# A change to a kernel

A Trainium2 kernel in raw Bass. Each change is traced through the code before it is run; then its result is given, and at the end why.

## The inputs

From the reference program:

~~~python
kernel_name = 'mk_audio_tower_d2_tok_audfeat768_r4_24239d'
~~~

The reference program's inputs, by name, type and shape:

~~~text
x: float32 [4, 64, 750]
L0_tok_w_t3: float32 [1, 4, 3]
L0_tok_b_t3: float32 [1]
L0_tok_w_c3: float32 [1, 4, 3]
L0_tok_b_c3: float32 [1]
L0_tok_w_t5: float32 [1, 4, 5]
L0_tok_b_t5: float32 [1]
L0_tok_w_c5: float32 [1, 4, 5]
L0_tok_b_c5: float32 [1]
L0_tok_w_t7: float32 [1, 4, 7]
L0_tok_b_t7: float32 [1]
L0_tok_w_c7: float32 [1, 4, 7]
L0_tok_b_c7: float32 [1]
L0_attn_Wq: float32 [192, 192]
L0_attn_Wk: float32 [192, 192]
L0_attn_Wv: float32 [192, 192]
L0_attn_Wo: float32 [192, 192]
L0_ffn_norm_w: float32 [192]
L0_ffn_router_w: float32 [8, 192]
L0_ffn_gate_w: float32 [8, 384, 192]
L0_ffn_up_w: float32 [8, 384, 192]
L0_ffn_down_w: float32 [8, 192, 384]
L1_attn_wq: float32 [192, 768]
L1_attn_wk: float32 [192, 768]
L1_attn_wv: float32 [192, 768]
L1_attn_wproj: float32 [768, 192]
L1_attn_bproj: float32 [192]
L1_attn_rk_v: float32 [30, 64]
L1_attn_rk_h: float32 [30, 64]
L1_attn_rv_v: float32 [30, 64]
L1_attn_rv_h: float32 [30, 64]
L1_ffn_Ws: float32 [192, 8]
L1_ffn_bs: float32 [8]
L1_ffn_W1: float32 [8, 192, 768]
L1_ffn_b1: float32 [8, 768]
L1_ffn_W2: float32 [8, 768, 192]
L1_ffn_b2: float32 [8, 192]
~~~

## The kernel

This version passes the check below. Parts that the changes do not touch are left out, as marked.

~~~python
import itertools
import numpy as np
import concourse.bass as bass
from concourse import mybir
from contextlib import ExitStack
F32 = mybir.dt.float32
F32R = mybir.dt.float32r
I32 = mybir.dt.int32
U32 = mybir.dt.uint32
ALU = mybir.AluOpType
ACT = mybir.ActivationFunctionType
AX = mybir.AxisListType
B, D, L = 4, 64, 750
KS = (3, 5, 7)
E = len(KS) * D
# ... lines 16 to 72 left out
        self.eng, self.sem, self.n = eng, sem, 0
# ... lines 74 to 88 left out
NE, SLOT = 8, 128
BEHIND = 5
BELOW = 23424
def token_mixer_and_attention(nc, keep, A, h, ident, W4, st, w1, wr, row):
    ctx = ExitStack()
    with ctx:
        def sb(name, shape, dt=F32):
            return ctx.enter_context(nc.sbuf_tensor(name, shape, dt))
        def sem(name):
            return keep.enter_context(nc.semaphore(name))
# ... lines 99 to 172 left out
        s_w1, s_wh = [sem(f"s_w1_{e}") for e in range(NE)], sem("s_wh")
# ... lines 174 to 211 left out
        def _(pool):
# ... lines 213 to 239 left out
            for j in range(3):
                pool.wait_ge(s_w4hi, j + 1)
                pool.tensor_tensor(w4[:, j, 1, :], raw[:, j, 0, :], w4[:, j, 0, :].bitcast(F32), ALU.subtract
                                   ).then_inc(s_w4lo, 1)
                pool.wait_ge(s_w4lo, 2 * j + 1)
                pool.tensor_tensor(w4[0:64, j, 3, :], raw[0:64, j, 1, :], w4[0:64, j, 2, :].bitcast(F32), ALU.subtract
# ... lines 246 to 398 left out
        def _(act):
# ... lines 400 to 433 left out
            def round_weights(e):
# ... lines 435 to 437 left out
                nc.scalar.activation(w1[0:64, e, 2, :], w1[0:64, e, 3, :].bitcast(F32), ACT.Copy).then_inc(s_wh, 1)
# ... lines 439 to 483 left out
        def _(dve):
# ... lines 485 to 488 left out
            def rest_of_weights(e, part):
                dve.wait_ge(s_wh, (e - BEHIND) % NE + 1)
                if part == 0:
                    v.tensor_tensor(w1[:, e, 1, :], w1[:, e, 1, :].bitcast(F32), w1[:, e, 0, :].bitcast(F32),
                                    ALU.subtract)
                else:
                    v.tensor_tensor(w1[0:64, e, 3, :], w1[0:64, e, 3, :].bitcast(F32), w1[0:64, e, 2, :].bitcast(F32),
                                    ALU.subtract)
# ... lines 497 to 532 left out
            link(v.tensor_tensor(rtc[:, 0, :], rtc[:, 0, :], bm[0:D, 0, :], ALU.subtract))
# ... lines 534 to 554 left out
            link(v.tensor_tensor(ag, hg, mg.unsqueeze(2).broadcast_to([P, NT, 3]), ALU.subtract))
# ... lines 556 to 584 left out
            rest_of_weights(5, 0)
# ... lines 586 to 594 left out
            rest_of_weights(5, 1)
            for b in range(B):
# ... lines 597 to 605 left out
                rest_of_weights(one, 0)
                rest_of_weights(one, 1)
                if two is not None:
                    rest_of_weights(two, 0)
# ... lines 610 to 614 left out
                if two is not None:
                    rest_of_weights(two, 1)
# ... lines 617 to 626 left out
                    dve.wait_ge(s_yt, t - 1)
                link(v.reciprocal(rden[:, t % 2, :], ps[t % 2][0:P, E:E + H0]))
                v.tensor_tensor(yn[:, t % 2, :].rearrange("p (h e) -> p h e", e=FEAT),
                                ps[t % 2][0:P, 0:E].rearrange("p (h e) -> p h e", e=FEAT),
                                rden[:, t % 2, :].unsqueeze(2).broadcast_to([P, H0, FEAT]), ALU.mult).then_inc(s_yn, 1)
                if t >= 2:
                    residual(t - 2)
                if t >= 4:
                    statistics(t - 4)
            residual(NT - 2)
            residual(NT - 1)
            for t in range(NT - 4, NT):
                statistics(t)
            dve.wait_ge(s_one, NT)
SLOT_BITS = SLOT.bit_length() - 1
# ... lines 642 to 648 stand in the diff
FIRST = ((0, 0), (0, 1), (1, 0), (2, 2), (2, 3))
ROUNDED_FIRST = ((0, 0), (1, 0), (2, 2), (0, 1), (2, 3))
BHI, BLO = 64, 65
NTOK = NT * P
ROW_PARTS = (slice(0, 112), slice(112, P))
class Moe:
    def __init__(self, name, top, width, gated):
        self.name, self.top, self.width, self.gated = name, top, width, gated
        self.tiles = (NT * P * top - NE) // SLOT + NE
        self.turns = (self.tiles - 2) // RING
        self.rest = self.tiles - RING * self.turns
        assert 2 <= self.rest
        self.cols = 2 * width if gated else width
        self.kc = width // 128
        self.wide = E if gated else 2 * E
# ... lines 664 to 670 left out
def moe(nc, keep, A, h, ident, cfg, out, st=None, w1=None, wr=None, row=None, room=None, share=None, Y=None,
# ... lines 672 to 674 left out
    with ctx:
        def sb(n, shape, dt=F32):
            return ctx.enter_context(nc.sbuf_tensor(f"{name}_{n}", shape, dt))
        def sem(n):
            return keep.enter_context(nc.semaphore(f"{name}_{n}"))
# ... lines 680 to 737 left out
        part = None if cfg.gated else sb("part", [P, PARTS, NT], BF16)
        prob = None if cfg.gated else sb("prob", [128, S])
        tile0 = None if cfg.gated else sb("tile0", [P, top, NT, S], BF16)
        with ExitStack() as first:
            xnT = first.enter_context(nc.sbuf_tensor(f"{name}_xnT", [96, 2 * GROUP, 2, P], F32))
            lgT = first.enter_context(nc.sbuf_tensor(f"{name}_lgT", [128, NT // GROUP, P], F32))
            bias_hi, bias_lo = (None if cfg.gated else first.enter_context(
                nc.sbuf_tensor(f"{name}_bias_{x}", [NE, cfg.cols], F32R)) for x in ("hi", "lo"))
        with ExitStack() as early:
            def table(n, shape, dt):
                return early.enter_context(nc.sbuf_tensor(f"{name}_{n}", shape, dt))
# ... lines 749 to 753 left out
        with ExitStack() as early:
            tileP = None if cfg.gated else early.enter_context(
                nc.sbuf_tensor(f"{name}_tileP", [P, NT, PARTS, S], BF16))
# ... lines 757 to 776 left out
        s_w1 = {} if cfg.gated else {e: sem(f"w1_{e}") for e in range(LOADED, NE)}
        s_wb, s_wh, s_wl, s_xo = (None if cfg.gated else sem(k) for k in ("wb", "wh", "wl", "xo"))
# ... lines 779 to 781 left out
        s_part, s_prob, s_b2, s_hr, s_wbr = (None if cfg.gated else sem(k) for k in ("part", "prob", "b2", "hr", "wbr"))
# ... lines 783 to 785 left out
        def _(sp):
            if not cfg.gated:
                sp.dma_start(wr[:], A[f"{name}_wr"]).then_inc(s_r, 16)
                sp.dma_start(row[:], A[f"{name}_row"].partition_broadcast(P)).then_inc(s_r, 16)
                sp.dma_start(bias_lo[:].bitcast(F32), A[f"{name}_b1"]).then_inc(s_wb, 16)
                for e in range(LOADED, NE):
# ... lines 792 to 807 left out
            if not cfg.gated:
                sp.wait_ge(s_wb, 18)
                for row_, part in ((BHI, bias_hi), (BLO, bias_lo)):
                    sp.dma_start(w1[row_:row_ + 1, :, 3, :].bitcast(F32), part[:].bitcast(F32)).then_inc(s_wbr, 16)
# ... lines 812 to 874 left out
                        pool.wait_ge(s_hr, RING * i + (j + 1))
                    n = RING * i + j
                    gather(j, take[:, n + RING:n + RING + 1])
                    pool.wait_ge(s_y, n + 2)
                    scatter(j, give[:, n:n + 1])
            for j in range(rest):
                n = RING * turns + j
                pool.wait_ge(s_y, n + 2)
                scatter(j, give[:, n:n + 1])
            for j in range(RING):
                pool.wait_ge(s_in[j], 16 * (turns + 1))
                pool.wait_ge(s_st[j], 16 * (turns + 1 + (j < rest)))
        @block.tensor
        def _(pe):
            def keep_running(n):
# ... lines 890 to 896 stand in the diff
                    if t >= GROUP:
                        pe.wait_ge(s_rc, t - GROUP + 1)
                    for k in range(2):
                        last = nc.tensor.transpose(psG[t % 2][0:96, t // 2 % 2, k * P:(k + 1) * P],
                                                   xn[:, t, 96 * k:96 * k + 96], ident[0:P, 0:P])
                    last.then_inc(s_rt, 1)
            def logits(g):
                pe.wait_ge(s_rc, GROUP * g + GROUP)
                if g == 0 and not cfg.gated:
                    pe.wait_ge(s_r, 32)
                if g >= 2:
                    pe.wait_ge(s_lc, g - 1)
                for k in range(2):
                    for z in range(GROUP):
                        last = nc.tensor.matmul((psY, psX)[g % 2][32 * z:32 * z + 32, 0:P], wr[:, k, :],
# ... lines 912 to 939 left out
                            keep_running(ahead_of["sums"])
                        pe.wait_ge(s_b, (k * NT + t) // LANES + 1)
                    if k == 0 and cfg.gated:
                        pe.wait_ge(s_wt, t + 1)
                    last = nc.tensor.matmul(psY[:, 0:2 * S], lane1[:, k, t, :],
                                            tile1[:, k, t, :, :].rearrange("p n s -> p (n s)"),
                                            start=(k == 0 and t == 0), stop=(k == top - 1 and t == NT - 1))
            last.then_inc(s_rank, 1)
            def to_columns(buf):
                nc.tensor.transpose(psX[:, 0:SLOT], xg[:, buf, 0:128], ident[:])
                last = nc.tensor.transpose(psX[0:64, SLOT:2 * SLOT], xg[:, buf, 128:E], ident[:])
                last.then_inc(s_xt, 1)
            def first_products(buf, e, order=FIRST):
                half = cfg.cols // 2
# ... lines 954 to 960 stand in the diff
                        last = nc.tensor.matmul(psG[buf][:, g, 0:half], tokens,
                                                w1[0:rows_, bass.ds(e, 1), k, g * half:(g + 1) * half].rearrange(
                                                    "d o f -> d (o f)"),
                                                start=(x == 0), stop=(x == len(FIRST) - 1))
                    last.then_inc(s_gu, 1)
            def probabilities():
                pe.wait_ge(s_part, 1)
                for t in range(NT):
                    last = nc.tensor.matmul(psY[:, 256:256 + PARTS * S], lane1[:, 0, t, :],
                                            tileP[:, t, :, :].rearrange("p n s -> p (n s)"),
                                            start=(t == 0), stop=(t == NT - 1))
                last.then_inc(s_prob, 1)
            for j in range(2):
                keep_running(ahead_of["second" if j else "gather"])
# ... lines 975 to 987 left out
            else:
                pe.wait_ge(s_wbr, 32)
                pe.wait_ge(s_wh, NE - LOADED)
# ... lines 991 to 1026 left out
        def _(act):
# ... lines 1028 to 1042 left out
            def round_weights(e):
# ... lines 1044 to 1046 left out
                nc.scalar.activation(w1[0:64, e, 2, :], w1[0:64, e, 3, :].bitcast(F32), ACT.Copy).then_inc(s_wh, 1)
# ... lines 1048 to 1067 left out
            if not cfg.gated:
                act.wait_ge(s_wb, 16)
                nc.scalar.activation(bias_hi[:], bias_lo[:].bitcast(F32), ACT.Copy).then_inc(s_wb, 1)
# ... lines 1071 to 1073 left out
            if not cfg.gated:
                for e in range(LOADED, NE):
# ... lines 1076 to 1093 left out
                        act.wait_ge(s_h, RING * i + (j + 1))
                        nc.scalar.activation(act_g[:], psG[j % 2][:, 0, 0:384], ACT.Silu).then_inc(s_sg, 1)
                    else:
                        act.wait_ge(s_gu, 2 * RING * i + (2 * j + 2))
                        act.wait_ge(s_ht, RING * i + (j + 1))
                        nc.scalar.activation(hid[:].rearrange("p (a f) -> p a f", a=2), psG[j % 2][:, :, 0:384],
                                             ACT.Gelu).then_inc(s_h, 1)
                    if j < ahead:
                        act.wait_ge(s_xt, RING * i + (j + 3))
                        columns(j % 2)
            for i in range(turns):
                turn(i, RING, RING)
            turn(turns, rest, rest - 2)
        @block.vector
        def _(dve):
# ... lines 1109 to 1115 stand in the diff
                                       w1[0:64, e, 2, :].bitcast(F32), ALU.mult, ALU.subtract).then_inc(s_wl, 1)
            def rest_of_tokens(i, j):
                dve.wait_ge(s_xh, RING * i + (j + 1))
                v.tensor_tensor(xT[:, j % 2, 1, :], psX[:, 0:SLOT], xT[:, j % 2, 0, :].bitcast(F32), ALU.subtract)
                v.tensor_tensor(xT[64:128, j % 2, 2, :], psX[0:64, SLOT:2 * SLOT],
                                xT[0:64, j % 2, 2, :].bitcast(F32), ALU.subtract).then_inc(s_xc, 1)
                if not cfg.gated:
                    v.tensor_copy(hres[:, j % RING, :], xg[:, j % RING, E:2 * E]).then_inc(s_hr, 1)
            def normalise(t):
                v.tensor_scalar(n[:, t, :], h[:, t, :], mv[:, t, 0:1], rstd[:, t:t + 1], ALU.subtract,
                                ALU.mult).then_inc(s_n, 1)
            if cfg.gated:
                for t in range(NT):
                    v.bn_aggr(mv[:, t, :], st[:, t, :]).then_inc(s_v, 1)
                link.n += NT
# ... lines 1131 to 1143 left out
                        dve.wait_ge(s_na, t // 2 + 1)
                    else:
                        dve.wait_ge(s_n, t // 2 + 1)
                    v.scalar_tensor_tensor(xn[:, t, :], n[:, t, :], msq[:, t:t + 1], row[:], ALU.mult,
                                           ALU.mult).then_inc(s_xn, 1)
                    if t % 2 == 0 and t + 3 < NT:
                        normalise(t + 3)
            else:
                def spread(b):
                    v.tensor_scalar(rstd[:, b * CH:(b + 1) * CH], mv[:, b * CH:(b + 1) * CH, 1], EPS, None, ALU.add
                                    ).then_inc(s_ln, 1)
                spread(B - 1)
                for b in range(B):
                    if b == B - 1:
                        dve.wait_ge(s_sd, 1)
# ... lines 1159 to 1164 stand in the diff
            for bank, lo, hi in ((psH[0:P, 0], 0, 4 * GROUP), (psY[0:P], 4 * GROUP, NT)):
                lps = bank[:, 0:32 * (hi - lo)].rearrange("p (t x) -> p t x", x=32)[:, :, 0:NE]
                if cfg.gated:
                    link(v.tensor_copy(lg[:, lo:hi, :], lps))
                else:
                    link(v.tensor_tensor(lg[:, lo:hi, :], lps, row[:].unsqueeze(1).broadcast_to([P, hi - lo, NE]),
                                         ALU.add))
            link(v.tensor_reduce(lm[:], lg[:], AX.X, ALU.max))
            v.tensor_tensor(lg[:], lg[:], lm[:].unsqueeze(2).broadcast_to([P, NT, NE]), ALU.subtract).then_inc(s_ls, 1)
            def divided():
                link(v.tensor_reduce(lm[:], lg[:], AX.X, ALU.add))
                link(v.reciprocal(lm[:], lm[:]))
                for k in range(top):
                    link(v.tensor_tensor(pe_[:, k, :], pe_[:, k, :], lm[:], ALU.mult))
            dve.wait_ge(s_ex, 1)
            pr = lg
            dve.wait_ge(s_z, 2)
            for k in range(top):
                link(v.tensor_reduce(pe_[:, k, :], pr[:], AX.X, ALU.max))
                link(v.tensor_tensor(tmp[:], pr[:], pe_[:, k, :].unsqueeze(2).broadcast_to([P, NT, NE]), ALU.is_equal))
                link(v.scalar_tensor_tensor(tmp[:].rearrange("p t e -> p (t e)"), tmp[:].rearrange("p t e -> p (t e)"),
                                            -float(NE), iotx[:].rearrange("p t e -> p (t e)"), ALU.mult, ALU.add))
                link(v.tensor_reduce(idx[:], tmp[:], AX.X, ALU.min))
                link(v.tensor_tensor(oh[:, k, :, :], tmp[:], idx[:].unsqueeze(2).broadcast_to([P, NT, NE]),
                                     ALU.is_equal))
                if k + 1 < top:
                    link(v.scalar_tensor_tensor(left[:].rearrange("p t e -> p (t e)"),
                                                oh[:, k, :, :].rearrange("p t e -> p (t e)"), -2.0,
                                                lg[:].rearrange("p t e -> p (t e)"), ALU.mult, ALU.add))
                    pr = left
            if top == 2:
# ... lines 1196 to 1202 stand in the diff
            link(v.tensor_tensor_scan(inc[:].rearrange(flat), ones[:], tot[:].rearrange(flat), 0.0, ALU.mult, ALU.add))
            link(v.tensor_tensor(exc[:], inc[:], tot[:], ALU.subtract))
            link(v.tensor_tensor(cnt[:], inc[:, :, NT - 1], exc[:, :, 0], ALU.subtract))
            link(v.tensor_tensor(big[:], cnt[:].unsqueeze(2).broadcast_to([128, NE, NT]),
                                 iot128[:].unsqueeze(1).broadcast_to([128, NE, NT]), ALU.is_gt))
            link(v.tensor_reduce(nt_[:], big[:], AX.X, ALU.add))
            link(v.tensor_tensor_scan(cum[:], ones[:, 0:NE], nt_[:], 0.0, ALU.mult, ALU.add))
            link(v.tensor_tensor(cnt[:], cum[:], nt_[:], ALU.subtract))
            link(v.scalar_tensor_tensor(cnt[:], cnt[:], float(SLOT), exc[:, :, 0], ALU.mult, ALU.subtract))
            link(v.tensor_tensor(exc[:], exc[:], cnt[:].unsqueeze(2).broadcast_to([128, NE, NT]), ALU.add))
            link(v.tensor_tensor(pos, exc[0:P].rearrange("p e t -> p t e"),
                                 psG[0][0:P, 0, 0:NT * NE].rearrange("p (t e) -> p t e", e=NE), ALU.add))
            for k in range(top):
                link(v.tensor_tensor(tmp[:], pos, oh[:, k], ALU.mult))
# ... lines 1217 to 1260 left out
            link(v.tensor_tensor(who[:, 1, :], who[:, 1, :], padrow[:], ALU.mult))
            link(v.tensor_tensor(who[:, 0, :], who[:, 0, :], who[:, 1, :], ALU.add))
            link(v.tensor_scalar(who[:, 0, :], who[:, 0, :], -1.0, None, ALU.add))
            v.tensor_copy(give[:], who[:, 0, :]).then_inc(s_pos, 1)
            def normal_added(b):
                at_ = slice(b * CH, (b + 1) * CH)
                v.tensor_tensor(h[:, at_, :], h[:, at_, :], n[:, at_, :], ALU.add)
            if cfg.gated:
                owners()
                normal_added(0)
                normal_added(1)
                rest_of_tokens(0, 0)
                normal_added(2)
                rest_of_tokens(0, 1)
# ... lines 1275 to 1284 stand in the diff
                        link(v.tensor_tensor(lm[:], pe_[:, 0, :] if x == 0 else lm[:], part[:, x, :], ALU.subtract))
                dve.wait_ge(s_wbr, 32)
                v.tensor_tensor(tileP[:], tile0[:, 0].unsqueeze(2).broadcast_to([P, NT, PARTS, S]),
# ... lines 1288 to 1294 stand in the diff
            v.sem_inc(s_h, 1)
            v.sem_inc(s_hc, 1)
            v.sem_inc(s_y, 1)
            def gated_hidden(i, j):
                dve.wait_ge(s_gu, 2 * RING * i + (2 * j + 2))
                dve.wait_ge(s_sg, RING * i + (j + 1))
                dve.wait_ge(s_ht, RING * i + (j + 1))
                v.tensor_tensor(hid[:], act_g[:], psG[j % 2][:, 1, 0:384], ALU.mult).then_inc(s_h, 1)
            def hidden_columns(i, j):
                dve.wait_ge(s_ht, RING * i + (j + 2))
                dve.wait_ge(s_c, RING * i + (j + 1))
                v.tensor_copy(hidT[:].rearrange("p (a f) -> p a f", a=nH), psH[:, :, 0:384]).then_inc(s_hc, 1)
            def turn(i, count, ahead):
                for j in range(count):
                    if j < ahead - (count < RING):
# ... lines 1310 to 1341 left out
def moe_inputs(f):
# ... lines 1343 to 1348 left out
    return {
# ... lines 1350 to 1355 left out
        "m1_w1": t(f["L1_ffn_W1"].transpose(1, 0, 2)),
# ... lines 1357 to 1361 left out
HG = 6
AHEAD = 8
QLO = 2
# ... lines 1365 to 1415 left out
    oh[NVG, 0] = oh[RH - 64 + GRID, 0] = 1
    oh[ONE - 64] = 1
    out["oh"] = oh
    ohv = oh.copy()
    ohv[ONE - 64] = 0
    ohv[DEN - 64] = 1
    out["ohT"] = np.ascontiguousarray(ohv.T.reshape(CH, P, 64).transpose(1, 0, 2))
    t = np.ascontiguousarray
    for k in "qkv":
        out["w" + k] = f["L1_attn_w" + k]
    out["wp"] = t(f["L1_attn_wproj"].reshape(NH // 2, 128, E).transpose(1, 0, 2))
    out["bp"] = f["L1_attn_bproj"]
    return {"a1_" + k: v for k, v in out.items()}
class Room:
# ... lines 1430 to 1440 stand in the diff
        turning = sb("turning", [128, GRID * NVG])
        vhi, vlo = sb("vhi", [P, CH, HG, 128], F32R), sb("vlo", [P, CH, HG, HD], F32R)
        hn = sb("hn", [128, 3, L + 2], F32R)
        with ExitStack() as early:
            by_column = early.enter_context(nc.sbuf_tensor("a1_by_column", [128, NPR, L], F32))
        PT = sb("PT", [P, 2, 2 * HP])
        Phi, Plo = sb("Phi", [P, 2, 2 * HP], F32R), sb("Plo", [P, 2, 2 * HP], F32R)
        nb = outs[0:P].rearrange("p a l -> p (a l)")[:, 0:CH * E].rearrange("p (c e) -> p c e", e=E)
        rdb = qhi[:].bitcast(F32)[:, 0:NPR, :]
        dcol = sb("dcol", [L // 10, HG, 10])
        oh = pairs[64:128, NPR - 1, 0:L]
        ohT = PT[:, 1, 0:CH * 64].rearrange("p (c d) -> p c d", d=64)
        st = PT[:, 0, 0:6 * NT].rearrange("p (t s) -> p t s", s=6)
        rstd = sb("rstd", [P, NT])
# ... lines 1455 to 1463 left out
                                                               for b in range(2)] + [[tokens(later[1], k) for k in range(2)]]
        self.all = (wq, wkv, wp, rqv, rqh, rv, bp, qhi, qlo, khi, klo, work, pairs, outs, turning, vhi, vlo, hn, PT, Phi, Plo, nb, rdb, dcol, oh, ohT, st, rstd, mv_, mean, nmx, mrow, by_column)
def window_attention(nc, keep, A, h, ident, W4, room, share, Y0, s_back, mv1, rstd1, w11, X1):
    ctx = ExitStack()
    with ctx:
        def sem(n):
            return keep.enter_context(nc.semaphore(f"a1_{n}"))
        (wq, wkv, wp, rqv, rqh, rv, bp, qhi, qlo, khi, klo, work, pairs, outs, turning, vhi, vlo, hn, PT, Phi, Plo, nb, rdb, dcol, oh, ohT, st, rstd, mv_, mean, nmx, mrow, by_column) = room.all
        psS = [ctx.enter_context(nc.psum_tensor(f"a1_S{i}", [128, 2, 512], F32)) for i in range(2)]
        psM = ctx.enter_context(nc.psum_tensor("a1_M", [128, 2, 512], F32))
        psO = ctx.enter_context(nc.psum_tensor("a1_O", [128, 2, 512], F32))
        s_bpw, s_turning = sem("bpw"), sem("turning")
        s_bp = sem("bp")
        s_wkv, s_wq, s_wp = sem("wkv"), sem("wq"), sem("wp")
# ... lines 1478 to 1484 stand in the diff
            "columns_rounded": 3,
            "columns_ready": 3,
            "k_product": 12,
            "khi_ready": 12,
            "klo_ready": 12,
            "q_product": 12,
            "pairs_ready": 12,
            "work_ready": 12,
            "v_product": 12,
            "vhi_ready": 12,
            "vlo_ready": 12,
            "table_product": 2 * NTS,
            "table_rows_act": 2 * NTS,
            "table_rows_dve": 2 * NTS,
# ... lines 1499 to 1505 left out
            "scores_ready": 72,
# ... lines 1507 to 1526 left out
        def waiter(eng, i):
            def wait(name, k):
                eng.wait_ge(sg[name], i * PER[name] + k)
            return wait
# ... lines 1531 to 1534 left out
        def _(sp):
# ... lines 1536 to 1552 left out
            def turn(i, last_batch):
                wait = waiter(sp, i)
                for half in range(2):
                    def max_row(u):
                        wait("max_row", u + 1)
                        sp.dma_start(qhi[ONE:ONE + 1, u % HG, :].bitcast(F32),
# ... lines 1559 to 1566 left out
                        sp.dma_start(rdens[two, 0:1].rearrange("h s -> s h"), dcol[L // 10 - 1:L // 10, two, 9],
                                     allow_slow_non_contiguous=True).then_inc(s_dw, 16)
                        sp.wait_ge(s_dw, (2 * i + half) * (32 * NPR) + 32 * (pr + 1))
                        for par in range(2):
                            sp.dma_start(rdb[64 * par:64 * par + 64, pr, 0:L],
                                         rdens[2 * pr + par, 0:L].partition_broadcast(64)).then_inc(s_db, 16)
                    u0 = half * HG
                    max_row(u0)
                    max_row(u0 + 1)
                    wait("row_scores", u0 * CH + AHEAD)
                    if not (half and last_batch):
                        load_keys_and_queries(1 - half)
                    sp.dma_start(wp[:], A["a1_wp"][:, half * NPR:(half + 1) * NPR]).then_inc(s_wp, 16)
                    if half and last_batch:
                        wait("k_product", 12)
# ... lines 1582 to 1588 stand in the diff
                        if u + 2 < u0 + HG:
                            max_row(u + 2)
                        wait("out_dve", u + 1)
                        sp.dma_start(dens[u % HG:u % HG + 1, 0:HP], work[DEN:DEN + 1, u % HG, 0:HP]).then_inc(s_dr, 16)
                        wait("out_act", u + 1)
                        sp.dma_start(dens[u % HG:u % HG + 1, HP:L], work[DEN:DEN + 1, u % HG, HP:L]
                                     ).then_inc(s_dr, 16)
                        if u % 2:
                            inverse(u % HG // 2)
                        if half and last_batch and u - u0 < B - 1:
                            waiter(sp, B - 2)("h_updated", 12)
                            b = u - u0
                            for ps in ROW_PARTS:
                                sp.dma_start(X1[b * L:(b + 1) * L, E:2 * E].rearrange("(c p) e -> p c e", p=P)[ps],
                                             h[ps, b * CH:(b + 1) * CH, :]).then_inc(s_next, 16)
                    if half == 0:
                        load_values(i, 1)
                    elif not last_batch:
# ... lines 1607 to 1613 left out
        def _(pool):
            for u in range(HG):
                pool.memset(klo[64:128, u].bitcast(F32), 0.0)
            for u in range(QLO):
                pool.memset(qlo[64:128, u].bitcast(F32), 0.0)
# ... lines 1619 to 1625 left out
            def queries_rest(i, half):
                wait = waiter(pool, i)
                for u in range(half * HG, half * HG + HG):
                    wait("qhi_ready", u + 1)
                    if u % HG >= QLO:
                        wait("scores_ready", (u - QLO + 1) * CH)
                    pool.tensor_tensor(qlo[0:ONE, u % HG % QLO, :], work[0:ONE, u % HG, 0:L],
                                       qhi[0:ONE, u % HG, :].bitcast(F32), ALU.subtract
# ... lines 1634 to 1651 left out
                    pool.sem_inc(s_turning, 1)
                    pool.tensor_copy(to[:, pr, :, 0:GRID], rows[:, pr, 0:FULL, :])
                    pool.tensor_copy(to[:, pr, :, GRID:NVG], last_row[:, pr])
                    last = pool.tensor_copy(by_column[:, pr, full:L - 1].rearrange("p (b a) -> p b a", a=GRID),
                                            rows[:, pr, FULL:GRID, :])
                last.then_inc(sg["pairs_turned"], 1)
            for i in range(B - 1):
                queries_rest(i, 0)
                turn_pairs(i, 0)
                divide(i, 0)
                queries_rest(i, 1)
                turn_pairs(i, 1)
                divide(i, 1)
            queries_rest(B - 1, 0)
# ... lines 1666 to 1671 stand in the diff
            if turned:
                lo = NVG * min(g, FULL) + (NVG - 1) * max(g - FULL, 0)
                return by_column[:, :, lo:lo + n]
            return pairs[:, :, g:g + GRID * (n - 1) + 1:GRID]
        def group_tokens(view, side, g, n):
            lo = g * (GRID if side == "v" else NVG)
            return view[:, :, lo:lo + n]
        def grid_rows(view, first, gs, n):
            lo = first + GRID * gs[0]
            return view[:, :, lo:lo + n * len(gs)].rearrange("p h (g n) -> p h g n", n=n)
        def grid_columns(view, first, gs, n):
            return view[:, :, first:first + GRID * n].rearrange("p h (n g) -> p h n g", g=GRID)[
                :, :, :, gs[0]:gs[0] + len(gs)]
        def relative_rows(eng, wait, half, par, copy, done):
            for m, (side, runs) in enumerate(TABLE_SETS):
# ... lines 1687 to 1702 left out
        def _(pe):
# ... lines 1704 to 1742 left out
            def fill(i, half, x, last_batch):
# ... lines 1744 to 1748 left out
                elif not last_batch:
# ... lines 1750 to 1840 left out
            def row_scores(wait, u, c, bank):
                for a in range(2):
                    last = nc.tensor.matmul(bank[0:P, a, 0:376], qhi[0:ONE, u % HG, c * P:(c + 1) * P],
                                            khi[0:ONE, u % HG, a * 374:a * 374 + 376], start=True, stop=True)
# ... lines 1845 to 1917 left out
            def words(i, half, last_batch):
                wait = waiter(pe, i)
                u0 = half * HG
                def scores(u, c):
# ... lines 1922 to 1928 left out
                    q1, q2 = qhi[:, u % HG, :], qlo[:, u % HG % QLO, :]
                    for x, (kk, qq) in enumerate(((khi, q1), (khi, q2), (klo, q1))):
# ... lines 1931 to 1933 left out
                    last.then_inc(sg["scores_ready"], 1)
# ... lines 1935 to 1956 left out
                for x in range(HG * CH):
                    if x > first:
                        fill(i, half, x, last_batch)
# ... lines 1960 to 1968 left out
                    elif x == first:
                        wait("max_row", u0 + HG)
                        fill(i, half, x, last_batch)
# ... lines 1972 to 1976 left out
            def turn(i, last_batch):
                words(i, 0, last_batch)
# ... lines 1979 to 1983 left out
                words(i, 1, last_batch)
                if last_batch:
# ... lines 1986 to 2012 left out
            pe.wait_ge(s_w, 16 * 3)
            pe.wait_ge(s_oz, 1)
            query_tables(None, 0, 0, False, 12)
            boundary(None, (0, 0))
            pe.wait_ge(s_og, 1)
            for i in range(B - 1):
                turn(i, False)
            turn(B - 1, True)
        @block.scalar
        def _(act):
            act.wait_ge(s_ln, 1)
            nc.scalar.activation(rstd[:, 0:CH], rstd[:, 0:CH], ACT.Sqrt).then_inc(s_sd, 1)
            act.wait_ge(s_oh, 32)
            for hh in range(HG):
# ... lines 2027 to 2034 stand in the diff
            def copy_tokens(i, g):
                wait = waiter(act, i)
                wait("tokens_turned", g + 1)
                at = slice(2 * g * P, 2 * (g + 1) * P)
                if g == 0:
                    nc.scalar.activation(hn[:, 0, L:L + 1], psM[:, 0, 0:1], ACT.Copy)
                    nc.scalar.activation(hn[0:64, 2, L:L + 1], psM[0:64, 0, 2 * P:2 * P + 1], ACT.Copy)
                nc.scalar.activation(hn[:, 0, at], psM[:, g % 2, 0:2 * P], ACT.Copy)
                nc.scalar.activation(hn[0:64, 2, at], psM[0:64, g % 2, 2 * P:4 * P], ACT.Copy
                                     ).then_inc(sg["columns_rounded"], 1)
            def keys_part(i, half, n):
                waiter(act, i)("k_product", half * 6 + n + 1)
                pr, a = n // 2, n % 2
                for par in range(2):
                    last = nc.scalar.activation(khi[0:64, 2 * pr + par, a * HALF:(a + 1) * HALF],
# ... lines 2050 to 2060 left out
            def fill(i, half, x, last_batch):
# ... lines 2062 to 2066 left out
                elif not last_batch:
# ... lines 2068 to 2085 left out
            def boundary(old, new):
# ... lines 2087 to 2102 left out
                for x in range(HG):
                    nc.scalar.activation(qhi[0:ONE, x, :], work[0:ONE, x, 0:L], ACT.Copy
# ... lines 2105 to 2117 left out
            def words(i, half, last_batch):
# ... lines 2119 to 2135 left out
                def turn_sums(u, part):
                    by_column = turning[RH:128, :].rearrange("p (b a) -> p b a", a=NVG)
                    by_row = work[RH:128, u % HG, 0:GRID * GRID].rearrange("p (a b) -> p b a", b=GRID)
                    if part == 0:
                        wait("out_dve", u + 1)
                        wait("out_act", u + 1)
                        if u > u0:
                            wait("sums_back", half * (HG - 1) + u - u0)
                        nc.scalar.activation(by_column[:, 0:14, 0:GRID], by_row[:, 0:14, :], ACT.Copy)
                        return
                    nc.scalar.activation(by_column[:, 14:GRID, 0:GRID], by_row[:, 14:GRID, :], ACT.Copy)
                    nc.scalar.activation(by_column[:, 0:FULL + 1, GRID], work[RH:128, u % HG, GRID * GRID:L], ACT.Copy
                                         ).then_inc(sg["sums_turned"], 1)
                for x in range(HG * CH):
                    u, c = divmod(u0 * CH + x, CH)
# ... lines 2151 to 2157 stand in the diff
                        wait("values_added", wd - 1)
                    for to in (Phi, PT):
                        last = nc.scalar.activation(to[:, wd % 2, :].rearrange("p (a l) -> p a l", a=2),
                                                    psS[wd % 2][0:P, :, 0:HP], ACT.Exp, scale=SCALE)
                    last.then_inc(sg["exp_ready"], 1)
                    if c == 0 and u > u0:
                        output(u - 1)
                    if c in (2, 3) and u > u0:
                        turn_sums(u - 1, c - 2)
                fill(i, half, HG * CH - 1, last_batch)
                output(u0 + HG - 1)
            def turn(i, last_batch):
                words(i, 0, last_batch)
                keys_part(i, 1, 4)
                keys_part(i, 1, 5)
                value_tables(i, 0)
                boundary((i, 0), (i, 1))
                words(i, 1, last_batch)
                if last_batch:
                    act.wait_ge(s_ln, 3)
                    value_tables(i, 1)
# ... lines 2179 to 2184 stand in the diff
                    queries_part(i + 1, 0, 3)
                    keys_part(i + 1, 0, 4)
                    keys_part(i + 1, 0, 5)
                    value_tables(i, 1)
                    boundary((i, 1), (i + 1, 0))
            copy_tokens(0, 0)
            copy_tokens(0, 1)
            copy_tokens(0, 2)
            for n in range(4):
                keys_part(0, 0, n)
            for n in range(6):
                queries_part(0, 0, n)
                if n:
                    work_rows(0, 0, n - 1)
# ... lines 2199 to 2206 left out
        def _(dve):
# ... lines 2208 to 2240 left out
            def normalise(i, c):
                t = i * CH + c
                v.tensor_scalar(nb[:, c, :], h[:, bass.ds(t, 1), :].rearrange("p o e -> p (o e)"),
                                mean[:, bass.ds(t, 1)], rstd[:, bass.ds(t, 1)], ALU.subtract,
                                ALU.mult).then_inc(sg["tokens_normal"], 1)
            def split_tokens(i, g):
                waiter(dve, i)("columns_rounded", g + 1)
                at = slice(2 * g * P, 2 * (g + 1) * P)
                if g == 0:
                    v.tensor_tensor(hn[:, 1, L:L + 1], psM[:, 0, 0:1], hn[:, 0, L:L + 1].bitcast(F32), ALU.subtract)
                    v.tensor_tensor(hn[64:128, 2, L:L + 1], psM[0:64, 0, 2 * P:2 * P + 1],
                                    hn[0:64, 2, L:L + 1].bitcast(F32), ALU.subtract)
                v.tensor_tensor(hn[:, 1, at], psM[:, g % 2, 0:2 * P], hn[:, 0, at].bitcast(F32), ALU.subtract)
                v.tensor_tensor(hn[64:128, 2, at], psM[0:64, g % 2, 2 * P:4 * P], hn[0:64, 2, at].bitcast(F32),
                                ALU.subtract).then_inc(sg["columns_ready"], 1)
# ... lines 2256 to 2259 left out
            def keys_part(i, half, n):
                waiter(dve, i)("khi_ready", half * 6 + n + 1)
                pr, a = n // 2, n % 2
                for par in range(2):
                    to = slice(a * HALF, (a + 1) * HALF)
                    last = v.tensor_tensor(klo[0:64, 2 * pr + par, to], psM[64 * par:64 * par + 64, a, a:a + HALF],
                                           khi[0:64, 2 * pr + par, to].bitcast(F32), ALU.subtract)
                last.then_inc(sg["klo_ready"], 1)
            def fill(i, half, x, last_batch):
# ... lines 2269 to 2271 left out
                elif not last_batch:
# ... lines 2273 to 2283 left out
            def next_rests(x):
                dve.wait_ge(s_w11h, 3 * (x + 1))
                for src, hi in ((w11[:, x, 1, :], w11[:, x, 0, :]), (w11[0:64, x, 3, :], w11[0:64, x, 2, :])):
                    v.scalar_tensor_tensor(src, src.bitcast(F32), 1.0, hi.bitcast(F32), ALU.mult, ALU.subtract)
# ... lines 2288 to 2317 left out
            def boundary(old, new):
                def values_rest(c):
# ... lines 2320 to 2323 left out
                    v.tensor_tensor(vlo[:, c, :, :],
                                    (psO, psS[1])[c > 1][0:P, c % 2, 0:HG * HD].rearrange("p (h d) -> p h d", d=HD),
                                    vhi[:, c, :, 0:64].bitcast(F32), ALU.subtract).then_inc(sg["vlo_ready"], 1)
# ... lines 2327 to 2409 left out
            def words(i, half, last_batch):
# ... lines 2411 to 2424 left out
                for x in range(HG * CH):
# ... lines 2426 to 2432 left out
                    if x > 0:
                        fill(i, half, x - 1, last_batch)
                    wait("exp_ready", wd + 1)
                    v.tensor_tensor(Plo[:, wd % 2, :], PT[:, wd % 2, :], Phi[:, wd % 2, :].bitcast(F32),
                                    ALU.subtract).then_inc(sg["exp_rest"], 1)
# ... lines 2438 to 2445 left out
                    if half == 1 and not last_batch:
                        if 16 <= x < 16 + CH:
                            normalise(i + 1, x - 16)
                    if half == 1 and last_batch:
# ... lines 2450 to 2453 left out
                fill(i, half, HG * CH - 1, last_batch)
                output(u0 + HG - 1)
            def turn(i, last_batch):
                words(i, 0, last_batch)
# ... lines 2458 to 2461 left out
                words(i, 1, last_batch)
                if last_batch:
# ... lines 2464 to 2512 left out
def build(nc, A, out):
    ctx = ExitStack()
    with ctx:
# ... lines 2516 to 2521 left out
        with ExitStack() as ahead:
            w11 = ahead.enter_context(nc.sbuf_tensor("m1_w1_ahead", [128, NE, 4, MOE1.cols], F32R))
        with ExitStack() as early:
# ... lines 2525 to 2541 left out
            window_attention(nc, third, A, h, ident, W4, room, share, Y0, s_back, mv1, rstd1, w11, X1)
        second.close()
        last = Stage(None)
        moe(nc, last, A, h, ident, MOE1, out, w1=w11, mv=mv1, rstd=rstd1, X=X1)
# ... lines 2546 to 2551 left out
    arrays, A = {}, {}
# ... lines 2553 to 2555 left out
        A[name] = nc.dram_tensor(f"in_{name}", a.shape, mybir.dt.from_np(a.dtype), kind="ExternalInput").ap()
# ... lines 2557 to 2560 left out
~~~

## The check

Each version is built for the chip and then run in the instruction-level simulator with its race detector on. The run must end, and the outputs must be finite and agree with the reference within bounds. A version can fail by a data race, a semaphore race, a deadlock, NaN or inf, wrong values, a read of memory that it has not written, or a refusal by the build. The simulator fills memory that was never written with NaN and refuses most reads of bytes that still belong to an earlier tile.

## Change 1, to the kernel above

~~~diff
--- before.py
+++ after.py
@@ -642,7 +642,8 @@
 BF16 = mybir.dt.bfloat16
 RING = 4
 GROUP = 4
-LOADED = 2
+LOADED = 5
+IN_WORDS = 2
 WEIGHTS_AT = 14
 LANES = 12
 PARTS = 3
@@ -890,7 +891,7 @@
                 for _ in range(n):
                     nc.tensor.matmul(spare[:, 0:128], ident[:], ident[:], start=True, stop=True)
             ahead_of = dict(zip(("tiles", "rank", "list", "sums", "gather", "second", "shares", "rests"),
-                                (16, 26, 60, 3, 28, 12, 0, 0) if cfg.gated else (6, 18, 44, 3, 26, 3, 2, 38)))
+                                (16, 26, 60, 3, 28, 12, 0, 0) if cfg.gated else (6, 18, 44, 3, 26, 3, 4, 20)))
             def turn_tiles(g):
                 for t in range(GROUP * g, GROUP * g + GROUP):
                     pe.wait_ge(s_xn if cfg.gated else s_n, t + 1)
@@ -954,7 +955,7 @@
                 for g in range(2):
                     for x, (m, k) in enumerate(order):
                         if order is ROUNDED_FIRST and k == 1 and g == 0:
-                            pe.wait_ge(s_wl, NE - LOADED)
+                            pe.wait_ge(s_wl, NE - IN_WORDS)
                         tokens, rows_ = xT[:, buf, m, :], 128
                         if k == 3 and not cfg.gated:
                             tokens, rows_ = xB[0:BLO + 1, buf, :], BLO + 1
@@ -1109,7 +1110,8 @@
             v = nc.vector
             link = Chain(dve, s_v)
             def rest_of_weights(e):
-                dve.wait_ge(s_wh, e - LOADED + 1)
+                if e >= LOADED:
+                    dve.wait_ge(s_wh, e - LOADED + 1)
                 v.scalar_tensor_tensor(w1[:, e, 1, :], w1[:, e, 1, :].bitcast(F32), 1.0, w1[:, e, 0, :].bitcast(F32),
                                        ALU.mult, ALU.subtract)
                 v.scalar_tensor_tensor(w1[0:64, e, 3, :], w1[0:64, e, 3, :].bitcast(F32), 1.0,
@@ -1159,6 +1161,8 @@
                         link(v.reciprocal(rstd[:, b * CH:(b + 1) * CH], rstd[:, b * CH:(b + 1) * CH]))
                     for t in range(b * CH, (b + 1) * CH):
                         normalise(t)
+                for e in range(IN_WORDS, LOADED):
+                    rest_of_weights(e)
             dve.wait_ge(s_lg, NT // GROUP)
             if not cfg.gated:
                 dve.wait_ge(s_r, 32)
@@ -1196,7 +1200,9 @@
                 v.tensor_tensor(msk[:], oh[:, 0], oh[:, 1], ALU.add).then_inc(s_m, 1)
             else:
                 v.tensor_copy(msk[:], oh[:, 0]).then_inc(s_m, 1)
-                divided()
+                dve.wait_ge(s_wb, 17)
+                v.tensor_tensor(bias_lo[:], bias_lo[:].bitcast(F32), bias_hi[:].bitcast(F32), ALU.subtract
+                                ).then_inc(s_wb, 1)
             dve.wait_ge(s_rank, 1)
             flat = "p e t -> p (e t)"
             link(v.tensor_copy(tot[:], psG[0][:, 1, 0:NT * NE].rearrange("p (t e) -> p e t", e=NE)))
@@ -1275,10 +1281,8 @@
                 divided()
                 normal_added(3)
             else:
-                dve.wait_ge(s_wb, 17)
-                v.tensor_tensor(bias_lo[:], bias_lo[:].bitcast(F32), bias_hi[:].bitcast(F32), ALU.subtract
-                                ).then_inc(s_wb, 1)
                 owners()
+                divided()
                 for x in range(PARTS):
                     link(v.tensor_copy(part[:, x, :], pe_[:, 0, :] if x == 0 else lm[:]))
                     if x + 1 < PARTS:
@@ -1288,7 +1292,7 @@
                                 part[:].rearrange("p x t -> p t x").unsqueeze(3).broadcast_to([P, NT, PARTS, S]),
                                 ALU.mult).then_inc(s_part, 1)
                 for e in range(LOADED, NE):
-                    if e == NE - 4:
+                    if e == NE - 2:
                         rest_of_tokens(0, 0)
                     rest_of_weights(e)
                 rest_of_tokens(0, 1)
@@ -1430,11 +1434,12 @@
     def __init__(self, nc, sb):
         wq, wkv = sb("wq", [128, 4, HG * HD], F32R), sb("wkv", [128, 4, HG * HD], F32R)
         rqv, rqh = sb("rqv", [128, NVG + 1, 64]), sb("rqh", [128, GRID + 1, 64])
+        qlo = sb("qlo", [128, QLO, L], F32R)
+        khi, klo = sb("khi", [128, HG, L], F32R), sb("klo", [128, HG, L], F32R)
         wp = sb("wp", [128, NPR, E])
         rv = sb("rv", [128, NVG + 1, 64])
         bp = sb("bp", [P, E])
-        qhi, qlo = sb("qhi", [128, HG, L], F32R), sb("qlo", [128, QLO, L], F32R)
-        khi, klo = sb("khi", [128, HG, L], F32R), sb("klo", [128, HG, L], F32R)
+        qhi = sb("qhi", [128, HG, L], F32R)
         work = sb("work", [128, HG, LW])
         pairs = sb("pairs", [128, NPR, L])
         outs = sb("outs", [128, NPR, LW])
@@ -1478,7 +1483,7 @@
         s_w, s_oh, s_oz, s_og = sem("w"), sem("oh"), sem("oz"), sem("og")
         s_v, s_ln, s_sd = sem("v"), sem("ln"), sem("sd")
         s_sum, s_sum3 = sem("sum"), sem("sum3")
-        s_next, s_w11, s_w11h = sem("next"), sem("w11"), sem("w11h")
+        s_next, s_w11, s_w11b, s_w11h = sem("next"), sem("w11"), sem("w11b"), sem("w11h")
         PER = {
             "tokens_normal": CH,
             "tokens_turned": 3,
@@ -1582,7 +1587,7 @@
                         wait("q_product", 12)
                         wait("v_product", 12)
                         wait("table_product", 2 * NTS)
-                        for e in range(LOADED):
+                        for e in range(IN_WORDS):
                             sp.dma_start(w11[:, e, 1, :].bitcast(F32), A["m1_w1"][0:128, e]).then_inc(s_w11, 16)
                             sp.dma_start(w11[0:64, e, 3, :].bitcast(F32), A["m1_w1"][128:E, e]).then_inc(s_w11, 16)
                     for u in range(u0, u0 + HG):
@@ -1666,6 +1671,10 @@
             turn_pairs(B - 1, 0)
             divide(B - 1, 0)
             queries_rest(B - 1, 1)
+            waiter(pool, B - 1)("scores_ready", 72)
+            for x in range(IN_WORDS, LOADED):
+                pool.dma_start(w11[:, x, 1, :].bitcast(F32), A["m1_w1"][0:128, x]).then_inc(s_w11b, 16)
+                pool.dma_start(w11[0:64, x, 3, :].bitcast(F32), A["m1_w1"][128:E, x]).then_inc(s_w11b, 16)
         def query_tokens(side, g, n, turned):
             if side == "v":
                 return pairs[:, :, GRID * g:GRID * g + n]
@@ -2027,8 +2036,10 @@
                 nc.scalar.activation(khi[64:128, hh, :], oh, ACT.Copy)
             def next_weights(n):
                 x, part = divmod(n, 3)
+                if x >= IN_WORDS and part == 0:
+                    act.wait_ge(s_w11b, 32 * (x - IN_WORDS + 1))
                 if n == 0:
-                    act.wait_ge(s_w11, 32 * LOADED)
+                    act.wait_ge(s_w11, 32 * IN_WORDS)
                 to, src = ((w11[:, x, 0, :], w11[:, x, 1, :]), (w11[64:128, x, 2, :], w11[0:64, x, 3, :]),
                            (w11[0:64, x, 2, :], w11[0:64, x, 3, :]))[part]
                 nc.scalar.activation(to, src.bitcast(F32), ACT.Copy).then_inc(s_w11h, 1)
@@ -2151,7 +2162,7 @@
                     wd = u * CH + c
                     if x > 0:
                         fill(i, half, x - 1, last_batch)
-                    if half == 1 and last_batch and WEIGHTS_AT <= x < WEIGHTS_AT + 3 * LOADED:
+                    if half == 1 and last_batch and WEIGHTS_AT <= x < WEIGHTS_AT + 3 * IN_WORDS:
                         next_weights(x - WEIGHTS_AT)
                     wait("scores_ready", wd + 1)
                     if wd >= u0 * CH + 2:
@@ -2179,6 +2190,8 @@
                     done = slice(0, (B - 1) * CH)
                     nc.scalar.activation(rstd1[:, done], rstd1[:, done], ACT.Sqrt).then_inc(s_sd, 1)
                     act.wait_ge(s_next, 16 * len(ROW_PARTS) * (B - 1))
+                    for n in range(3 * IN_WORDS, 3 * LOADED):
+                        next_weights(n)
                 else:
                     queries_part(i + 1, 0, 1)
                     queries_part(i + 1, 0, 2)
~~~

### Trace

1. The diff, hunk by hunk.
   - `LOADED` goes 2→5 and `IN_WORDS = 2` is new.
   - `ahead_of` gets new filler counts for "shares" and "rests".
   - The PE wait on `s_wl` becomes `NE - IN_WORDS`.
   - `rest_of_weights` waits on `s_wh` only for `e >= LOADED`.
   - DVE splits experts 2..4 before the `s_lg` wait.
   - The `bias_lo` subtraction moves ahead of the `s_rank` wait, and `divided()` moves behind `owners()`.
   - `rest_of_tokens(0, 0)` moves to `e == 6`.
   - `Room` places `qlo, khi, klo` right after `rqh`.
   - Semaphore `s_w11b` is new. SP loads experts 0..1 only, and Pool loads 2..4 with six DMAs on `s_w11b`.
   - ACT waits on `s_w11b` per expert, rounds 0..1 inside the words, and rounds 2..4 at the end of the last batch.

2. Do the counters of the last stage still agree? `s_wl` gets one increment per `rest_of_weights(e)`: e = 2, 3, 4 early and 5, 6, 7 later. That is 6, and PE waits `NE - IN_WORDS` = 6. `s_wh` is raised by ACT for e = 5, 6, 7. DVE waits 1, 2, 3 and PE waits `NE - LOADED` = 3. `s_w1` now has keys 5..7, matching the loops over `range(LOADED, NE)`. The numbers match.

3. Do the early splits of experts 2..4 have their inputs? They read `w1[:, e, 1]` and `w1[:, e, 0]`. `w1=w11` is passed in, and the high parts come from `next_weights` at n = 6..14 in the attention kernel: x = 2, 3, 4 with three parts each. Those run in ACT's last turn, before `moe` starts. Each name has a writer. The code at the stage boundary is left out.

4. The bias hunk. ACT waits `s_wb` 16, then raises it to 17. DVE waits 17 and raises it to 18. SP waits 18 and issues the two row DMAs. The old and new sequences have the same values, only earlier on DVE. `dve.wait_ge(s_wbr, 32)` still stands before `tileP`, which may reuse that space. The destination is rows 64 and 65 of `w1[..., 3, :]`, while `rest_of_weights` touches rows 0:64 of slot 3. The bytes are disjoint.

5. Moving `divided()`: it reads `lg` and `pe_`, and writes `lm` and `pe_`. The later reader is the `part` loop, which still follows it. The gated branch also runs `owners()` before `divided()`, so `owners` leaves the same inputs intact in that layout. The body of `owners` is left out. The `s_m` increment sits on `tensor_copy(msk[:], ...)`, unaffected. Nothing printed breaks.

6. Space under w11. `first_products` slices columns as two halves of 384, so an expert takes 4 × 768 × 4 = 12288 bytes per partition. Experts 0..1 end at 24576 and experts 0..4 at 61440. In `Room`, taking HD = 64, GRID = 27 and NVG = 28 (defining lines left out, inferred from L = 750): wq 6144, wkv 6144, rqv 29·256 = 7424 and rqh 28·256 = 7168 end at 26880. If w11 starts where Room does (lines left out), experts 2..4 lie over the tail of rqh, then qlo, khi and part of klo. The total size is unchanged, since the tensors are only permuted.

7. Are those tensors dead when Pool starts its DMAs? Pool executes `waiter(pool, B - 1)("scores_ready", 72)`, that is 3·72 + 72 = 288, the last scores of the last batch. Scores read `khi`, `qlo` and `klo`. `row_scores` reads `khi` earlier in PE order, since its maxima feed the scores. The Trainium skill's TensorE page states that matmuls complete in program order, so the last increment covers them all. DVE and ACT writes to `klo` and `khi` precede those matmuls through `klo_ready` and `khi_ready`. For the rqh tail, table products also precede the final scores on PE. `wp`, `rv` and `qhi`, which are still needed, now lie above klo, and so does `bp`. Data ordering holds on the printed lines.

8. Is the Pool DMA legal? Source and destination are both viewed as F32, so there is no cast. It loads HBM to SBUF with contiguous rows. The build should take it.

9. Now the six DMAs on one semaphore. Pool issues, with no wait between them, x = 2 (two DMAs), x = 3 (two) and x = 4 (two), each `.then_inc(s_w11b, 16)`. The final total is 96. ACT runs `act.wait_ge(s_w11b, 32 * (x - IN_WORDS + 1))`: 32 for x = 2, 64 for x = 3, 96 for x = 4. Can 32 be reached by something other than the two DMAs of x = 2? All six can be in flight at the wait. The Trainium skill's "DMA: Bandwidth & Descriptors" page says two DMAs in flight sharing a semaphore let a wait for 16·(k+1) pass before DMA k has landed, because DMA k+1's early engine completions fill the count. These six DMAs are not ordered with each other even on one queue.

10. Does another line close it? `act.wait_ge(s_next, 16 * len(ROW_PARTS) * (B - 1))` comes before the new loop, but it counts SP's stores of `h`, not Pool's loads. Nothing on Pool separates the pairs. The issue order on Pool gives no completion order. The waits for 32 and 64 are therefore ambiguous. Only 96 is exact, and it is reached after x = 2 and x = 3 have been read.

11. Compare the older load: SP's four DMAs on `s_w11` are waited once with `32 * IN_WORDS` = 64, the full total. In `moe`, each late expert has its own `s_w1[e]`. Those forms avoid partial counts, and the new one does not. The same gap also leaves the reads of `w11[:, 2, 1, :]` unordered with their DMA, but its origin is the wait on `s_w11b`.

12. Remaining place: `next_rests` on DVE waits `s_w11h` at 3(x+1), ACT increments in order. With its first trips x = 0, 1 giving 3 and 6, it stays consistent. Its caller is left out.

13. Weighing. Counters, placement and liveness trace clean as far as printed. The one fault found is structural: partial-count waits at 32 and 64 on `s_w11b` while six unordered DMAs increment it. It does not depend on values, and no deadlock arises because 96 is always reached. The forecast is that the race detector reports a semaphore race at the first of these waits.

Verdict before the run: it fails with a semaphore race (chance of passing: 19 in 100).

### Result

The version failed with a semaphore race.

~~~text
SemaphoreRace: Activation (I-20465) waits for semaphore $232 a1_w11b >= 32, which can be met by Pool (I-9714) (incremented it to 16), Pool (I-9715) (incremented it to 32) and also by Pool (I-9718) (incremented it to 80), Pool (I-9719) (incremented it to 96): on hardware the wait may pass after either.
~~~

## Trying a fix

Steps 9 and 10 found it: `a1_w11b >= 32` is the x = 2 wait; I-9714 and I-9715 bring 16 and 32, while I-9718 and I-9719 (80, 96), the x = 4 pair, could stand in. One wait for all 96 is exact and needs no new semaphore.

~~~diff
--- before.py
+++ after.py
@@ -2037,6 +2037,6 @@
             def next_weights(n):
                 x, part = divmod(n, 3)
-                if x >= IN_WORDS and part == 0:
-                    act.wait_ge(s_w11b, 32 * (x - IN_WORDS + 1))
+                if n == 3 * IN_WORDS:
+                    act.wait_ge(s_w11b, 32 * (LOADED - IN_WORDS))
                 if n == 0:
                     act.wait_ge(s_w11, 32 * IN_WORDS)
~~~

At n = 6 ACT waits for 32 * 3 = 96, the sum of all six increments, so no uncounted increment remains and every expert has landed before its first rounding. Pool does not depend on these roundings, so no deadlock is added, and no space or semaphore is taken. What remains is a second fault behind this one: the reordered `Room`, the moved `divided()` and the bias hunk rest partly on left-out lines. Chance of passing: 77 in 100.

The patched version passed the check.

The run confirms that one wait for the full total ends the race; no chip run of the patched version is shown. The patch cures the fault. The check found no second fault behind this one: what the try says remains was only a risk. The patch gives up an overlap: expert 2 can no longer be rounded while the loads of experts 3 and 4 are still landing, nor expert 3 while that of expert 4 is, which a semaphore per expert would have kept. The reordered `Room`, the moved `divided()` and the bias hunk passed only together, so none is proven alone.

## Why change 1 failed

A wait for part of the count of several DMAs is safe only if each uncounted increment is ordered after the wait or after the counted increments; issue order on Pool supplies neither. Before the change, experts 2 to 4 each had their own `s_w1[e]`. A chip can be harmed too: `next_weights(6)` could round bytes that have not landed, and the Trainium skill's "DMA: Bandwidth & Descriptors" reports stale reads from such sharing. No chip run of this kernel is shown.

The trace in hindsight. Steps 9 and 10 decided it, and they hold. Step 6 rested on inferred HD, GRID and NVG and on an assumed common start of `w11` and `Room`. Steps 3, 5, 7 and 12 leaned on left-out code: the stage boundary, `owners()`, the table products and the caller of `next_rests`. The patched version changes only the wait, so the bias order, the early splits and the Pool loads over the freed tensors passed the check with it; this settles nothing about them on a chip.

To carry over. When a change batches several DMAs onto one semaphore, compare each wait with the total of all that may be in flight; a wait for a part of that total proves no particular DMA landed, even if one queue issued them in order, unless each increment left uncounted is ordered after the wait or after the counted ones.
